# A change to a kernel

A Trainium2 kernel in Tile for eight cores. Each change is traced through the code before it is run; then its result is given, and at the end why.

## The inputs

From the reference program:

~~~python
kernel_name = 'mk_decoder_preln_d1_seqx_r4_38d478'
~~~

The reference program's inputs, by name, type and shape, before any split over the cores:

~~~text
x: bfloat16 [4, 512, 512]
ctx_1024: bfloat16 [4, 512, 256]
L0_attn_W_DKV_w: bfloat16 [128, 512]
L0_attn_W_DKV_b: bfloat16 [128]
L0_attn_W_UK_w: bfloat16 [2048, 128]
L0_attn_W_UK_b: bfloat16 [2048]
L0_attn_W_UV_w: bfloat16 [2048, 128]
L0_attn_W_UV_b: bfloat16 [2048]
L0_attn_W_KR_w: bfloat16 [64, 128]
L0_attn_W_KR_b: bfloat16 [64]
L0_attn_W_DQ_w: bfloat16 [384, 512]
L0_attn_W_DQ_b: bfloat16 [384]
L0_attn_W_UQ_w: bfloat16 [2048, 384]
L0_attn_W_UQ_b: bfloat16 [2048]
L0_attn_W_QR_w: bfloat16 [64, 128]
L0_attn_W_QR_b: bfloat16 [64]
L0_attn_W_O_w: bfloat16 [512, 2048]
L0_attn_W_O_b: bfloat16 [512]
L0_xattn_Wq: bfloat16 [128, 256]
L0_xattn_bq: bfloat16 [128]
L0_xattn_Wk: bfloat16 [128, 256]
L0_xattn_bk: bfloat16 [128]
L0_ffn_router_w: bfloat16 [8, 512]
L0_ffn_wg: bfloat16 [8, 512, 352]
L0_ffn_wu: bfloat16 [8, 512, 352]
L0_ffn_wd: bfloat16 [8, 352, 512]
L0_ffn_sg: bfloat16 [512, 704]
L0_ffn_su: bfloat16 [512, 704]
L0_ffn_sd: bfloat16 [704, 512]
~~~

## The kernel

This version passes the check below.

~~~python
import concourse.bass as bass
import concourse.tile as tile
from concourse import mybir
F32 = mybir.dt.float32
BF = mybir.dt.bfloat16
F16 = mybir.dt.float16
F32R = mybir.dt.float32r
ALU = mybir.AluOpType
ACT = mybir.ActivationFunctionType
AX = mybir.AxisListType
ALL8 = ("core_a", "core_b", "hbm")
BATCH = ("core_a", "core_b")
NH = 16
E, H = 8, 352
HS = 704
def input_shard_spec():
    return {
        "x": (BATCH, None, None),
        "ctx_1024": (BATCH, None, None),
        "L0_attn_W_UV_w": (ALL8, None),
        "L0_attn_W_UV_b": (ALL8,),
        "L0_attn_W_O_w": (None, ALL8),
    }
def kernel(tc, ins, outs):
    nc = tc.nc
    out = outs[0]
    I = {k.replace("L0_attn_", "").replace("L0_xattn_", "x").replace("L0_ffn_", "f"): v for k, v in ins.items()}
    from contextlib import ExitStack
    with ExitStack() as es:
        es.enter_context(nc.allow_non_contiguous_dma(reason="small bias columns"))
        sb = es.enter_context(tc.sbuf_pool(name="sb", bufs=1))
        wk = es.enter_context(tc.sbuf_pool(name="wk", bufs=2))
        ps = es.enter_context(tc.psum_pool(name="ps", bufs=2))
        off_pe = nc.tensor.snap((nc.tensor.partition_id() % 2) * 256)
        half_pl = nc.gpsimd.snap(nc.gpsimd.partition_id() % 2)
        wuq = sb.tile([128, NH, 384], BF, name="wuq", tag="wq")
        wuk = sb.tile([128, NH, 128], BF, name="wuk", tag="wuk")
        wuv = sb.tile([128, 2, 128], BF, name="wuv")
        wo = sb.tile([128, 4, 256], BF, name="wo")
        bq = sb.tile([128, NH], BF, name="bq")
        bv = sb.tile([128, 2], BF, name="bv")
        xraw = sb.tile([128, 4, 512], BF, name="xraw", tag="r4a")
        ctx = sb.tile([128, 4, 256], BF, name="ctx", tag="ctx")
        wdkv = sb.tile([128, 512], BF, name="wdkv")
        wdq = sb.tile([128, 3, 512], BF, name="wdq", tag="wdq")
        xbb = sb.tile([128, 2], BF, name="xbb")
        bo = sb.tile([128, 512], BF, name="bo")
        xwq = sb.tile([128, 256], BF, name="xwq")
        xwk = sb.tile([128, 256], BF, name="xwk")
        rw = sb.tile([8, 512], BF, name="rw")
        def pcol(v):
            return v[:].rearrange("(c p) -> p c", p=128)
        UQ = I["W_UQ_w"][:, :].rearrange("(h p) c -> p h c", p=128)
        UK = I["W_UK_w"][:, :].rearrange("(h p) c -> p h c", p=128)
        X = I["x"][0, :, :].rearrange("(t p) d -> p t d", p=128)
        bcol = sb.tile([128, 8], F32, name="bcol")
        nc.sync.dma_start(out=xraw[:, 0:2], in_=X[:, 0:2])
        nc.sync.dma_start(out=xraw[:, 2:4], in_=X[:, 2:4])
        nc.gpsimd.dma_start(out=bcol[:, 0:1], in_=pcol(I["W_DKV_b"]))
        nc.gpsimd.dma_start(out=bcol[:, 1:4], in_=pcol(I["W_DQ_b"]))
        nc.sync.dma_start(out=wdkv[:], in_=I["W_DKV_w"][:, :])
        nc.sync.dma_start(out=wdq[:], in_=I["W_DQ_w"][:, :].rearrange("(c p) d -> p c d", p=128))
        nc.sync.dma_start(out=wuk[:], in_=UK)
        nc.scalar.dma_start(out=bq[:], in_=pcol(I["W_UQ_b"]))
        nc.sync.dma_start(out=wuq[:, 0:4], in_=UQ[:, 0:4])
        nc.sync.dma_start(out=wo[:], in_=I["W_O_w"][:, :].rearrange("(c p) d -> p c d", p=128))
        nc.sync.dma_start(out=wuv[:], in_=I["W_UV_w"][:, :].rearrange("(h p) c -> p h c", p=128))
        nc.sync.dma_start(out=bv[:], in_=pcol(I["W_UV_b"]))
        nc.sync.dma_start(out=wuq[:, 4:8], in_=UQ[:, 4:8])
        nc.sync.dma_start(out=wuq[:, 8:12], in_=UQ[:, 8:12])
        nc.sync.dma_start(out=wuq[:, 12:16], in_=UQ[:, 12:16])
        nc.sync.dma_start(out=bo[:], in_=I["W_O_b"][:].partition_broadcast(128))
        nc.sync.dma_start(out=ctx[:], in_=I["ctx_1024"][0, :, :].rearrange("(t p) d -> p t d", p=128))
        nc.sync.dma_start(out=xwq[:], in_=I["xWq"][:, :])
        nc.sync.dma_start(out=xwk[:], in_=I["xWk"][:, :])
        nc.sync.dma_start(out=xbb[:, 0:1], in_=pcol(I["xbq"]))
        nc.sync.dma_start(out=xbb[:, 1:2], in_=pcol(I["xbk"]))
        nc.sync.dma_start(out=rw[:], in_=I["frouter_w"][:, :])
        sg = sb.tile([128, 4, HS], BF, name="sg")
        su = sb.tile([128, 4, HS], BF, name="su")
        sd = sb.tile([128, 6, 512], BF, name="sd")
        nc.sync.dma_start(out=sg[:], in_=I["fsg"][:, :].rearrange("(c p) h -> p c h", p=128))
        nc.sync.dma_start(out=su[:], in_=I["fsu"][:, :].rearrange("(c p) h -> p c h", p=128))
        nc.sync.dma_start(out=sd[:, 0:5, :], in_=I["fsd"][0:640, :].rearrange("(c p) d -> p c d", p=128))
        nc.sync.dma_start(out=sd[0:64, 5, :], in_=I["fsd"][640:704, :])
        EW = 2 * 4 * H + 3 * 512
        we = {}
        def load_expert(e, tag):
            w = sb.tile([128, EW], BF, name=f"we{e}", tag=tag)
            nc.sync.dma_start(out=w[:, 0:4 * H].rearrange("p (c h) -> p c h", c=4), in_=I["fwg"][e].rearrange("(c p) h -> p c h", p=128))
            nc.sync.dma_start(out=w[:, 4 * H:8 * H].rearrange("p (c h) -> p c h", c=4), in_=I["fwu"][e].rearrange("(c p) h -> p c h", p=128))
            nc.sync.dma_start(out=w[:, 8 * H:8 * H + 1024].rearrange("p (c d) -> p c d", c=2), in_=I["fwd"][e, 0:256, :].rearrange("(c p) d -> p c d", p=128))
            nc.sync.dma_start(out=w[0:96, 8 * H + 1024:], in_=I["fwd"][e, 256:352, :])
            we[e] = w
        for e in range(E - 1):
            load_expert(e, f"we{e}")
        idf = sb.tile([128, 128], F32, name="idf")
        nc.gpsimd.memset(idf[:], 0.0)
        nc.gpsimd.affine_select(out=idf[:], in_=idf[:], compare_op=ALU.not_equal, fill=1.0, base=0,
                                pattern=[[-1, 128]], channel_multiplier=1)
        idb = sb.tile([128, 128], BF, name="idb")
        nc.vector.tensor_copy(idb[:], idf[:])
        idh = sb.tile([128, 128], F16, name="idh")
        nc.vector.tensor_copy(idh[:], idf[:])
        ones = sb.tile([128, 128], F16, name="ones")
        nc.gpsimd.memset(ones[:], 1.0)
        nhalf = sb.tile([128, 4], F32, name="nhalf")
        nc.gpsimd.memset(nhalf[:], -0.5)
        def p_s():
            return ps.tile([128, 2, 512], F32, name="p_s", tag="s", bufs=2)
        def p_a():
            return ps.tile([128, 512], F32, name="p_a", tag="a", bufs=3)
        def p_t(dt):
            return ps.tile([128, 1024], dt, name="p_t", tag="t", bufs=1)
        mm = nc.tensor.matmul
        G8 = [list(range(8))]
        def ln_stats(srcs, name):
            nt = len(srcs)
            mv = sb.tile([128, nt, 2], F32, name=name + "_mv")
            ve = sb.tile([128, nt], F32, name=name + "_ve")
            rs = sb.tile([128, nt], F32, name=name + "_rs")
            for t, src in enumerate(srcs):
                st = wk.tile([128, 6], F32, name="bnst", bufs=4)
                nc.vector.bn_stats(out=st[:], in_=src)
                nc.vector.bn_aggr(out=mv[:, t, :], in_=st[:])
            nc.vector.tensor_scalar_add(ve[:], mv[:, :, 1], 1e-5)
            nc.gpsimd.tensor_tensor(out=rs[:], in0=ve[:], in1=nhalf[:, 0:nt], op=ALU.pow)
            return mv, rs
        ET = mybir.EngineType
        tiles = {}
        wdkvT = sb.tile([128, 4, 128], F32R, name="wdkvT", tag="wdkvT")
        wdqT = sb.tile([128, 4, 384], F32R, name="wdqT", tag="wdqT")
        xT = sb.tile([128, 4, 512], F32R, name="xT", tag="xT")
        cqT = sb.tile([128, 3, 256], F32R, name="cqT")
        ckvT = sb.tile([128, 512], F32R, name="ckvT")
        ckv = sb.tile([128, 4, 128], F16, name="ckv")
        qbs = sb.tile([128, NH], F32, name="qbs")
        scale = 1.0 / (128.0 ** 0.5)
        def st_wdkvT():
            pt = p_t(BF)
            for c in range(4):
                nc.tensor.transpose(pt[:, c * 128:(c + 1) * 128], wdkv[:, c * 128:(c + 1) * 128], idb[:])
            nc.scalar.copy(wdkvT[:].rearrange("p c k -> p (c k)"), pt[:, 0:512])
        def st_wdqT(g):
            pt = p_t(BF)
            for k in range(2):
                for j in range(3):
                    c = g * 2 + k
                    nc.tensor.transpose(pt[:, (k * 3 + j) * 128:(k * 3 + j + 1) * 128], wdq[:, j, c * 128:(c + 1) * 128], idb[:])
            nc.scalar.copy(wdqT[:, g * 2:g * 2 + 2, :].rearrange("p c k -> p (c k)"), pt[:, 0:768])
        def st_xn(t, mv, rs, mrs, k):
            xn = sb.tile([128, 512], F32, name=f"l1_n{t}", tag=f"xn{t}")
            if t % 2 == 0:
                nc.vector.tensor_scalar(out=xn[:], in0=xraw[:, t, :], scalar1=mv[:, k, 0:1], scalar2=rs[:, k:k + 1],
                                        op0=ALU.subtract, op1=ALU.mult)
            else:
                nc.scalar.activation(xn[:], xraw[:, t, :], ACT.Identity, bias=mrs[:, k:k + 1], scale=rs[:, k:k + 1])
            return xn
        def st_xT(t, xn):
            p = ps.tile([128, 512], F32, name="p_x", tag=("a" if t % 2 == 0 else "s"), bufs=(3 if t % 2 == 0 else 2))
            for c in range(4):
                nc.tensor.transpose(p[:, c * 128:(c + 1) * 128], xn[:, c * 128:(c + 1) * 128], idf[:])
            dst, srcp = xT[:, :, t * 128:(t + 1) * 128], p[:].rearrange("p (c q) -> p c q", c=4)
            if t % 2 == 0:
                nc.vector.tensor_copy(dst, srcp)
            else:
                nc.scalar.copy(dst, srcp)
        def st_cq(j):
            p = p_a()
            for c in range(4):
                mm(p[:, 0:256], lhsT=wdqT[:, c, j * 128:(j + 1) * 128], rhs=xT[:, c, bass.ds(off_pe, 256)], start=(c == 0), stop=(c == 3))
            nc.scalar.activation(cqT[:, j, :], p[:, 0:256], ACT.Identity, bias=bcol[:, 1 + j:2 + j])
        def st_ckv():
            p = ps.tile([128, 512], F32, name="p_x", tag="s", bufs=2)
            for c in range(4):
                mm(p[:], lhsT=wdkvT[:, c, :], rhs=xT[:, c, :], start=(c == 0), stop=(c == 3))
            nc.vector.tensor_scalar_add(ckvT[:], p[:], bcol[:, 0:1])
        def st_ckvn():
            p = ps.tile([128, 512], F32, name="p_x", tag="s", bufs=2)
            for t in range(4):
                nc.tensor.transpose(p[:, t * 128:(t + 1) * 128], ckvT[:, t * 128:(t + 1) * 128].bitcast(F32), idf[:])
            nc.scalar.copy(ckv[:].rearrange("p t k -> p (t k)"), p[:])
        def st_qb():
            p = p_a()
            for h in range(NH):
                mm(p[:, h:h + 1], lhsT=wuk[:, h, :], rhs=bq[:, h:h + 1], start=True, stop=True)
            nc.vector.tensor_scalar_mul(qbs[:], p[:, 0:NH], scale)
        def st_a(h):
            p = p_a()
            for c in range(3):
                mm(p[:, c * 128:(c + 1) * 128], lhsT=wuq[:, h, c * 128:(c + 1) * 128], rhs=wuk[:, h, :], start=True, stop=True)
            tiles["pA", h] = p
        def st_aev(h):
            p = tiles.pop(("pA", h))
            A = wk.tile([128, 384], F32R, name="A", bufs=4)
            if h % 2 == 0:
                nc.vector.tensor_copy(A[:], p[:, 0:384])
            else:
                nc.scalar.copy(A[:], p[:, 0:384])
            tiles["A", h] = A
        ctxT = sb.tile([128, 2, 512], BF, name="ctxT", tag="ctxT")
        xwT = sb.tile([128, 4, 128], BF, name="xwT")
        xqk = sb.tile([128, 2, 512], F32R, name="xqk")
        attT = sb.tile([128, 4, 512], F16, name="attT")
        def st_ctxT():
            nc.vector.tensor_copy(bcol[:, 4:6], xbb[:])
            pt = p_t(BF)
            for c in range(2):
                for t in range(4):
                    nc.tensor.transpose(pt[:, c * 512 + t * 128:c * 512 + (t + 1) * 128], ctx[:, t, c * 128:(c + 1) * 128], idb[:])
            nc.vector.tensor_copy(ctxT[:].rearrange("p c t -> p (c t)"), pt[:])
            pt = p_t(BF)
            for i, w in enumerate((xwq, xwk)):
                for c in range(2):
                    nc.tensor.transpose(pt[:, (i * 2 + c) * 128:(i * 2 + c + 1) * 128], w[:, c * 128:(c + 1) * 128], idb[:])
            nc.scalar.copy(xwT[:].rearrange("p c t -> p (c t)"), pt[:, 0:512])
        def st_xqk(i):
            p = p_a()
            for c in range(2):
                mm(p[:], lhsT=xwT[:, i * 2 + c, :], rhs=ctxT[:, c, :], start=(c == 0), stop=(c == 1))
            nc.scalar.activation(xqk[:, i, :], p[:], ACT.Identity, bias=bcol[:, 4 + i:5 + i])
        def st_xs(g):
            p = p_s()
            for k in range(2):
                m = g * 2 + k
                mm(p[:, k, :], lhsT=xqk[:, 0, m * 128:(m + 1) * 128], rhs=xqk[:, 1, :], start=True, stop=True)
            tiles["xs", g] = p
        def st_xt(g):
            P, _ = tiles.pop(("P", 100 + g))
            pt = p_t(F16)
            for n in range(4):
                for k in range(2):
                    nc.tensor.transpose(pt[:, n * 256 + k * 128:n * 256 + (k + 1) * 128], P[:, k, n * 128:(n + 1) * 128], idh[:])
            tiles["T", 100 + g] = pt
        def st_xev(g):
            pt = tiles.pop(("T", 100 + g))
            nc.vector.tensor_copy(attT[:, :, g * 256:(g + 1) * 256], pt[:].rearrange("p (n q) -> p n q", n=4))
        payB = sb.tile([128, 2 * 512 + 8], F16, name="payB")
        allB = sb.tile([128, 8, 2 * 512 + 8], F16, name="allB", tag="allB")
        woT = sb.tile([128, 2, 512], BF, name="woT", tag="ctx2")
        def st_woT():
            pt = p_t(BF)
            for h in range(2):
                for c in range(4):
                    nc.tensor.transpose(pt[:, h * 512 + c * 128:h * 512 + (c + 1) * 128], wo[:, c, h * 128:(h + 1) * 128], idb[:])
            nc.vector.tensor_copy(woT[:].rearrange("p h o -> p (h o)"), pt[:])
        def st_B(h):
            p = p_a()
            mm(p[:], lhsT=wuv[:, h, :], rhs=woT[:, h, :], start=True, stop=True)
            if h == 0:
                nc.scalar.copy(payB[:, h * 512:(h + 1) * 512], p[:])
            else:
                nc.vector.tensor_copy(payB[:, h * 512:(h + 1) * 512], p[:])
        def st_Bb():
            p = p_a()
            for c in range(4):
                for h in range(2):
                    mm(p[:, c:c + 1], lhsT=woT[:, h, c * 128:(c + 1) * 128], rhs=bv[:, h:h + 1], start=(h == 0), stop=(h == 1))
            nc.vector.tensor_copy(payB[:, 1024:1028], p[:, 0:4])
            nc.vector.tensor_tensor(out=payB[:, 1028:1032], in0=p[:, 0:4], in1=payB[:, 1024:1028], op=ALU.subtract)
        def st_Bsend():
            with tc.collective(replica_groups=G8, shared_outs=[allB[:]], sems=1) as cc:
                (sB,) = cc.sems
                cc.remote_dma_broadcast_einops(allB[:], payB[:], remote_sem=sB, repeat="R p f -> S p R f")
                cc.wait_inc(sB, 16, acquire=[allB[:]])
        obh = sb.tile([128, 2, 4], F16, name="obh")
        def st_obh():
            obs = sb.tile([128, 4], F32, name="obs")
            obp = sb.tile([128, 8, 4], F32, name="obp")
            nc.vector.tensor_tensor(out=obp[:], in0=allB[:, :, 1024:1028], in1=allB[:, :, 1028:1032], op=ALU.add)
            nc.vector.tensor_reduce(out=obs[:], in_=obp[:].rearrange("p r c -> p c r"), axis=AX.X, op=ALU.add)
            nc.vector.tensor_copy(obh[:, 0, :], obs[:])
            nc.vector.tensor_sub(obh[:, 1, :], obs[:], obh[:, 0, :])
        xbs = []
        def st_xb(t):
            xb = sb.tile([128, 512], F32, name=f"xb{t}", tag=f"xn{2 + t}")
            nc.gpsimd.tensor_tensor(out=xb[:], in0=xraw[:, bass.ds(half_pl * 2 + t, 1), :].rearrange("p a d -> p (a d)"), in1=bo[:], op=ALU.add)
            xbs.append(xb)
        UT = sb.tile([128, NH, 256], F16, name="UT", tag="xT")
        def st_q(h):
            p = p_a()
            A = tiles.pop(("A", h))
            for c in range(3):
                mm(p[:, 0:256], lhsT=A[:, c * 128:(c + 1) * 128], rhs=cqT[:, c, :], start=(c == 0), stop=(c == 2))
            qT = wk.tile([128, 256], F32R, name="qT", bufs=4)
            nc.scalar.activation(qT[:], p[:, 0:256], ACT.Identity, bias=qbs[:, h:h + 1], scale=scale)
            tiles["q", h] = qT
        def st_s(h):
            p = p_s()
            qT = tiles.pop(("q", h))
            for t in range(2):
                mm(p[:, t, :], lhsT=qT[:, t * 128:(t + 1) * 128], rhs=ckvT[:], start=True, stop=True)
            tiles["xs", h - 100] = p
        def st_soft(h):
            p = tiles.pop(("xs", h - 100))
            nmx = wk.tile([128, 2], F32, name="nmx", bufs=4)
            nc.vector.tensor_reduce(out=nmx[:], in_=p[:], axis=AX.X, op=ALU.max, negate=True)
            P = wk.tile([128, 2, 512], F16, name="P", bufs=5)
            den = wk.tile([128, 2], F32, name="den", bufs=4)
            for t in range(2):
                nc.scalar.activation(P[:, t, :], p[:, t, :], ACT.Exp, bias=nmx[:, t:t + 1], accum_out=den[:, t:t + 1])
            tiles["P", h] = (P, den)
        def st_norm(h):
            P, den = tiles["P", h]
            rden = wk.tile([128, 2], F32, name="rden", bufs=4)
            nc.vector.reciprocal(rden[:], den[:])
            for t in range(2):
                nc.gpsimd.tensor_scalar(out=P[:, t, :], in0=P[:, t, :], scalar1=rden[:, t:t + 1], scalar2=1.0, op0=ALU.mult, op1=ALU.mult)
        def st_t(h):
            P, _ = tiles.pop(("P", h))
            pt = p_t(F16)
            for n in range(4):
                for t in range(2):
                    nc.tensor.transpose(pt[:, n * 256 + t * 128:n * 256 + (t + 1) * 128], P[:, t, n * 128:(n + 1) * 128], idh[:])
            tiles["T", h] = pt
        def st_ev(h):
            PT = wk.tile([128, 4, 256], F16, name="PT", bufs=3)
            nc.vector.tensor_copy(PT[:].rearrange("p n q -> p (n q)"), tiles.pop(("T", h))[:])
            tiles["PT", h] = PT
        def st_u(h):
            PT = tiles.pop(("PT", h))
            p = p_a()
            for n in range(4):
                mm(p[:, 0:256], lhsT=ckv[:, n, :], rhs=PT[:, n, :], start=(n == 0), stop=(n == 3))
            tiles["U", h] = p
        def st_uev(h):
            nc.scalar.copy(UT[:, h, :], tiles.pop(("U", h))[:, 0:256])
        rwT = sb.tile([128, 4, 8], BF, name="rwT")
        def st_rwT():
            pt = p_t(BF)
            for c in range(4):
                nc.tensor.transpose(pt[:, c * 8:(c + 1) * 8], rw[:, c * 128:(c + 1) * 128], idb[0:8, 0:8])
            nc.scalar.copy(rwT[:].rearrange("p c e -> p (c e)"), pt[:, 0:32])
        x1 = sb.tile([128, 2, 512], F32, name="x1", tag="wdqT")
        x2 = sb.tile([128, 2, 512], F32, name="x2", tag="wuk")
        x1T = sb.tile([128, 4, 256], F16, name="x1T", tag="wdq")
        x2T = sb.tile([128, 4, 256], F16, name="x2T", tag="wdkvT")
        x2n = [None, None]
        pO = {}
        def st_o(t, h0, h1):
            if h0 == 0:
                if t == 0:
                    pO[0] = p_s()
            for h in range(h0, h1):
                r, hl = h // 2, h % 2
                mm(pO[0][:, t, :], lhsT=UT[:, h, t * 128:(t + 1) * 128], rhs=allB[:, r, hl * 512:(hl + 1) * 512], start=(h == 0), stop=False)
            if h1 == NH:
                for k in range(2):
                    for c in range(4):
                        mm(pO[0][:, t, c * 128:(c + 1) * 128], lhsT=obh[:, k, c:c + 1].to_broadcast([128, 128]), rhs=idh[:], start=False, stop=(k == 1 and c == 3))
                nc.vector.tensor_tensor(out=x1[:, t, :], in0=pO[0][:, t, :], in1=xbs[t][:], op=ALU.add)
        def ln_norm(src, t, tag):
            mv, rs = ln_stats([src], f"{tag}_{t}")
            xn = sb.tile([128, 512], F16, name=f"{tag}_n{t}", tag=f"xn{t}")
            nc.vector.tensor_scalar(out=xn[:], in0=src, scalar1=mv[:, 0, 0:1], scalar2=rs[:, 0:1], op0=ALU.subtract, op1=ALU.mult)
            return xn
        def ln_T(xn, t, xnT):
            pt = p_t(F16)
            for c in range(4):
                nc.tensor.transpose(pt[:, c * 128:(c + 1) * 128], xn[:, c * 128:(c + 1) * 128], idh[:])
            nc.scalar.copy(xnT[:, :, t * 128:(t + 1) * 128], pt[:, 0:512].rearrange("p (c q) -> p c q", c=4))
        def st_apply(t):
            p = p_a()
            for n in range(4):
                mm(p[:], lhsT=x1T[:, n, t * 128:(t + 1) * 128], rhs=attT[:, n, :], start=(n == 0), stop=(n == 3))
            nc.vector.tensor_tensor(out=x2[:, t, :], in0=p[:], in1=x1[:, t, :], op=ALU.add)
        with tc.manual_schedule(engines={ET.PE, ET.DVE, ET.Activation, ET.Pool}):
            def warm(n):
                pw = p_a()
                for i in range(n):
                    mm(pw[:, 0:128], lhsT=ones[:], rhs=ones[:], start=True, stop=True)
            warm(40)
            st01 = ln_stats([xraw[:, t, :] for t in (0, 1)], "l10")
            st23 = ln_stats([xraw[:, t, :] for t in (2, 3)], "l11")
            xn = {}
            for g, (mv, rs) in enumerate((st01, st23)):
                mrs = sb.tile([128, 2], F32, name=f"l1_mrs{g}")
                nc.vector.scalar_tensor_tensor(out=mrs[:], in0=mv[:, :, 0], scalar=-1.0, in1=rs[:], op0=ALU.mult, op1=ALU.mult)
                for k in range(2):
                    xn[2 * g + k] = st_xn(2 * g + k, mv, rs, mrs, k)
                if g == 0:
                    st_wdkvT()
                    st_xT(0, xn[0])
                    st_xT(1, xn[1])
            warm(10)
            st_wdqT(0)
            warm(10)
            st_wdqT(1)
            st_xT(2, xn[2])
            st_xT(3, xn[3])
            warm(8)
            st_ckv()
            for j in range(3):
                st_cq(j)
            st_qb()
            for h in range(3):
                st_a(h)
                st_aev(h)
                if h == 0:
                    st_q(0)
            st_ckvn()
            items = list(range(8)) + [100, 101] + list(range(8, NH))
            n_it = len(items)
            def at(j):
                return items[j] if 0 <= j < n_it else None
            heads = list(range(NH))
            nq = na = 0
            na = 3
            nq = 1
            st_q(1)
            nq = 2
            for i in range(n_it + 4):
                it = at(i)
                if it is not None:
                    if it < 100:
                        st_s(it)
                    else:
                        st_xs(it - 100)
                if at(i - 3) is not None:
                    if at(i - 3) < 100:
                        st_t(at(i - 3))
                    else:
                        st_xt(at(i - 3) - 100)
                if at(i - 4) is not None and at(i - 4) < 100:
                    st_u(at(i - 4))
                if it is not None and it < 100 and it + 2 < NH:
                    st_q(it + 2)
                if it is not None and it < 100 and it + 3 < NH:
                    st_a(it + 3)
                if it is not None:
                    st_soft(it)
                if at(i - 1) is not None:
                    st_norm(at(i - 1))
                if at(i - 3) is not None:
                    if at(i - 3) < 100:
                        st_ev(at(i - 3))
                    else:
                        st_xev(at(i - 3) - 100)
                if at(i - 4) is not None and at(i - 4) < 100:
                    st_uev(at(i - 4))
                if it is not None and it < 100 and it + 3 < NH:
                    st_aev(it + 3)
                if i == 0:
                    st_woT()
                if i == 1:
                    st_B(0)
                    st_B(1)
                    st_Bb()
                if i == 2:
                    st_Bsend()
                if i == 5:
                    st_ctxT()
                    st_rwT()
                if i == 6:
                    st_xqk(0)
                if i == 7:
                    st_xqk(1)
                if i == 14:
                    st_xb(0)
                if i == 15:
                    st_xb(1)
                if i == 17:
                    st_obh()
                if i == 18:
                    st_o(0, 0, 6)
                if i == 19:
                    st_o(0, 6, 12)
                if i == 20:
                    st_o(1, 0, 6)
                if i == 21:
                    st_o(0, 12, 15)
            st_o(0, 15, 16)
            a0 = ln_norm(x1[:, 0, :], 0, "l2")
            st_o(1, 6, 16)
            a1 = ln_norm(x1[:, 1, :], 1, "l2")
            ln_T(a0, 0, x1T)
            st_apply(0)
            x2n[0] = ln_norm(x2[:, 0, :], 0, "l3")
            ln_T(a1, 1, x1T)
            st_apply(1)
            x2n[1] = ln_norm(x2[:, 1, :], 1, "l3")
            ln_T(x2n[0], 0, x2T)
            ln_T(x2n[1], 1, x2T)
        load_expert(E - 1, "wq")
        def ew(e):
            w = we[e]
            return (w[:, 0:4 * H].rearrange("p (c h) -> p c h", c=4), w[:, 4 * H:8 * H].rearrange("p (c h) -> p c h", c=4),
                    w[:, 8 * H:].rearrange("p (c d) -> p c d", c=3))
        gate = sb.tile([128, 2, E], F32, name="gate")
        for t in range(2):
            p = p_a()
            for c in range(4):
                mm(p[:, 0:8], lhsT=x2T[:, c, t * 128:(t + 1) * 128], rhs=rwT[:, c, :], start=(c == 0), stop=(c == 3))
            nm = wk.tile([128, 1], F32, name="nm")
            nc.vector.tensor_reduce(out=nm[:], in_=p[:, 0:8], axis=AX.X, op=ALU.max, negate=True)
            ex = wk.tile([128, 8], F32, name="ex")
            sm = wk.tile([128, 1], F32, name="sm")
            nc.scalar.activation(ex[:], p[:, 0:8], ACT.Exp, bias=nm[:], accum_out=sm[:])
            rsm = wk.tile([128, 1], F32, name="rsm")
            nc.vector.reciprocal(rsm[:], sm[:])
            gs = wk.tile([128, 8], F32, name="gs")
            nc.vector.tensor_scalar_mul(gs[:], ex[:], rsm[:])
            top = wk.tile([128, 8], F32, name="top")
            nc.vector.max(out=top[:], in_=gs[:])
            mk = wk.tile([128, 8], F32, name="mk")
            dm = wk.tile([128, 1], F32, name="dm")
            nc.vector.scalar_tensor_tensor(out=mk[:], in0=gs[:], scalar=top[:, 1:2], in1=gs[:], op0=ALU.is_ge, op1=ALU.mult, accum_out=dm[:])
            dm2 = wk.tile([128, 1], F32, name="dm2")
            nc.vector.tensor_scalar_add(dm2[:], dm[:], 1e-20)
            rdm = wk.tile([128, 1], F32, name="rdm")
            nc.vector.reciprocal(rdm[:], dm2[:])
            nc.vector.tensor_scalar_mul(gate[:, t, :], mk[:], rdm[:])
        def ffn_half(wgt, wut, nh, tag):
            chunks = [(o, min(128, nh - o)) for o in range(0, nh, 128)]
            act = wk.tile([128, len(chunks), 256], BF, name="act", tag="act", bufs=2)
            for j, (o, n) in enumerate(chunks):
                p = p_a()
                for i, w in enumerate((wgt, wut)):
                    for c in range(4):
                        mm(p[0:n, i * 256:(i + 1) * 256], lhsT=w[:, c, o:o + n], rhs=x2T[:, c, :], start=(c == 0), stop=(c == 3))
                sl = wk.tile([128, 256], BF, name="sl", bufs=3)
                nc.scalar.activation(sl[0:n, :], p[0:n, 0:256], ACT.Silu)
                nc.vector.tensor_tensor(out=act[0:n, j, :], in0=p[0:n, 256:512], in1=sl[0:n, :], op=ALU.mult)
            return act, chunks
        acc = x2
        a, chunks = ffn_half(sg, su, HS, "sh")
        p = p_s()
        for t in range(2):
            for j, (o, n) in enumerate(chunks):
                mm(p[:, t, :], lhsT=a[0:n, j, t * 128:(t + 1) * 128], rhs=sd[0:n, j, :], start=(j == 0), stop=(j == len(chunks) - 1))
            nc.vector.tensor_tensor(out=acc[:, t, :], in0=p[:, t, :], in1=acc[:, t, :], op=ALU.add)
        res = sb.tile([128, 2, 512], BF, name="res", tag="r4a")
        for e in range(E):
            wge, wue, wde = ew(e)
            a, chunks = ffn_half(wge, wue, H, "ex")
            p = p_s()
            for t in range(2):
                for j, (o, n) in enumerate(chunks):
                    mm(p[:, t, :], lhsT=a[0:n, j, t * 128:(t + 1) * 128], rhs=wde[0:n, j, :], start=(j == 0), stop=(j == len(chunks) - 1))
                dst = res if e == E - 1 else acc
                nc.vector.scalar_tensor_tensor(out=dst[:, t, :], in0=p[:, t, :], scalar=gate[:, t, e:e + 1], in1=acc[:, t, :], op0=ALU.mult, op1=ALU.add)
        every = sb.tile([128, 8, 1024], BF, name="every", tag="allB")
        with tc.collective(replica_groups=G8, shared_outs=[every[:]], sems=1) as cc:
            (s,) = cc.sems
            cc.remote_dma_broadcast_einops(every[:], res[:].rearrange("p t d -> p (t d)"), remote_sem=s, repeat="R p f -> S p R f")
            cc.wait_inc(s, 16, acquire=[every[:]])
        nc.sync.dma_start(out=out[:, :, :].rearrange("b (h t p) d -> p (b h) t d", h=2, t=2),
                          in_=every[:].rearrange("p r (t d) -> p r t d", t=2))
~~~

## The check

Each version is built for the chip and then run in the instruction-level simulator with its race detector on. The run must end, and the outputs must be finite and agree with the reference within bounds. A version can fail by a data race, a semaphore race, a deadlock, NaN or inf, wrong values, a read of memory that it has not written, or a refusal by the build. The simulator fills memory that was never written with NaN and refuses most reads of bytes that still belong to an earlier tile. Tile gives a tile its slot at its first write; tiles of one tag take their slots in the order in which the code first writes them, while other ready work may be reordered; a deadlock over slots is found when the kernel is built. The race detector takes semaphore waits and drains, with what follows from them, as order. Queue order serves between TensorE's matmuls and transposes, except in the row-tile case below; on another engine it does not order a compute instruction's write after an earlier compute instruction's read, whatever the distance. It also counts as data races, when nothing orders them, two engines on one PSUM bank and 32-partition quadrant, reads included; two matmuls from different row tiles of one tiling mode into one bank and quadrant; and two Pool instructions in which different Q7 cores both read or both write the same 16 partitions, the cores being counted from each operand's start partition. A wait on an engine's compute instruction covers its earlier compute instructions. Most reads of SBUF or PSUM bytes last written under another tensor's name are refused, padding included.

## Change 1, to the kernel above

~~~diff
--- before.py
+++ after.py
@@ -60,12 +60,12 @@
         nc.gpsimd.dma_start(out=bcol[:, 1:4], in_=pcol(I["W_DQ_b"]))
         nc.sync.dma_start(out=wdkv[:], in_=I["W_DKV_w"][:, :])
         nc.sync.dma_start(out=wdq[:], in_=I["W_DQ_w"][:, :].rearrange("(c p) d -> p c d", p=128))
+        nc.sync.dma_start(out=wo[:], in_=I["W_O_w"][:, :].rearrange("(c p) d -> p c d", p=128))
+        nc.scalar.dma_start(out=bv[:], in_=pcol(I["W_UV_b"]))
+        nc.sync.dma_start(out=wuv[:], in_=I["W_UV_w"][:, :].rearrange("(h p) c -> p h c", p=128))
         nc.sync.dma_start(out=wuk[:], in_=UK)
         nc.scalar.dma_start(out=bq[:], in_=pcol(I["W_UQ_b"]))
         nc.sync.dma_start(out=wuq[:, 0:4], in_=UQ[:, 0:4])
-        nc.sync.dma_start(out=wo[:], in_=I["W_O_w"][:, :].rearrange("(c p) d -> p c d", p=128))
-        nc.sync.dma_start(out=wuv[:], in_=I["W_UV_w"][:, :].rearrange("(h p) c -> p h c", p=128))
-        nc.sync.dma_start(out=bv[:], in_=pcol(I["W_UV_b"]))
         nc.sync.dma_start(out=wuq[:, 4:8], in_=UQ[:, 4:8])
         nc.sync.dma_start(out=wuq[:, 8:12], in_=UQ[:, 8:12])
         nc.sync.dma_start(out=wuq[:, 12:16], in_=UQ[:, 12:16])
@@ -99,9 +99,7 @@
         nc.gpsimd.affine_select(out=idf[:], in_=idf[:], compare_op=ALU.not_equal, fill=1.0, base=0,
                                 pattern=[[-1, 128]], channel_multiplier=1)
         idb = sb.tile([128, 128], BF, name="idb")
-        nc.vector.tensor_copy(idb[:], idf[:])
         idh = sb.tile([128, 128], F16, name="idh")
-        nc.vector.tensor_copy(idh[:], idf[:])
         ones = sb.tile([128, 128], F16, name="ones")
         nc.gpsimd.memset(ones[:], 1.0)
         nhalf = sb.tile([128, 4], F32, name="nhalf")
@@ -110,6 +108,8 @@
             return ps.tile([128, 2, 512], F32, name="p_s", tag="s", bufs=2)
         def p_a():
             return ps.tile([128, 512], F32, name="p_a", tag="a", bufs=3)
+        def p_ab():
+            return ps.tile([128, 1024], BF, name="p_ab", tag="a", bufs=3)
         def p_t(dt):
             return ps.tile([128, 1024], dt, name="p_t", tag="t", bufs=1)
         mm = nc.tensor.matmul
@@ -142,22 +142,19 @@
                 nc.tensor.transpose(pt[:, c * 128:(c + 1) * 128], wdkv[:, c * 128:(c + 1) * 128], idb[:])
             nc.scalar.copy(wdkvT[:].rearrange("p c k -> p (c k)"), pt[:, 0:512])
         def st_wdqT(g):
-            pt = p_t(BF)
+            pt = ps.tile([128, 2048], BF, name="p_w", tag="s", bufs=2)
             for k in range(2):
                 for j in range(3):
                     c = g * 2 + k
                     nc.tensor.transpose(pt[:, (k * 3 + j) * 128:(k * 3 + j + 1) * 128], wdq[:, j, c * 128:(c + 1) * 128], idb[:])
             nc.scalar.copy(wdqT[:, g * 2:g * 2 + 2, :].rearrange("p c k -> p (c k)"), pt[:, 0:768])
-        def st_xn(t, mv, rs, mrs, k):
+        def st_xn(t, mv, rs, k):
             xn = sb.tile([128, 512], F32, name=f"l1_n{t}", tag=f"xn{t}")
-            if t % 2 == 0:
-                nc.vector.tensor_scalar(out=xn[:], in0=xraw[:, t, :], scalar1=mv[:, k, 0:1], scalar2=rs[:, k:k + 1],
-                                        op0=ALU.subtract, op1=ALU.mult)
-            else:
-                nc.scalar.activation(xn[:], xraw[:, t, :], ACT.Identity, bias=mrs[:, k:k + 1], scale=rs[:, k:k + 1])
+            nc.vector.tensor_scalar(out=xn[:], in0=xraw[:, t, :], scalar1=mv[:, k, 0:1], scalar2=rs[:, k:k + 1],
+                                    op0=ALU.subtract, op1=ALU.mult)
             return xn
         def st_xT(t, xn):
-            p = ps.tile([128, 512], F32, name="p_x", tag=("a" if t % 2 == 0 else "s"), bufs=(3 if t % 2 == 0 else 2))
+            p = p_a()
             for c in range(4):
                 nc.tensor.transpose(p[:, c * 128:(c + 1) * 128], xn[:, c * 128:(c + 1) * 128], idf[:])
             dst, srcp = xT[:, :, t * 128:(t + 1) * 128], p[:].rearrange("p (c q) -> p c q", c=4)
@@ -204,12 +201,12 @@
         attT = sb.tile([128, 4, 512], F16, name="attT")
         def st_ctxT():
             nc.vector.tensor_copy(bcol[:, 4:6], xbb[:])
-            pt = p_t(BF)
+            pt = p_ab()
             for c in range(2):
                 for t in range(4):
                     nc.tensor.transpose(pt[:, c * 512 + t * 128:c * 512 + (t + 1) * 128], ctx[:, t, c * 128:(c + 1) * 128], idb[:])
             nc.vector.tensor_copy(ctxT[:].rearrange("p c t -> p (c t)"), pt[:])
-            pt = p_t(BF)
+            pt = p_ab()
             for i, w in enumerate((xwq, xwk)):
                 for c in range(2):
                     nc.tensor.transpose(pt[:, (i * 2 + c) * 128:(i * 2 + c + 1) * 128], w[:, c * 128:(c + 1) * 128], idb[:])
@@ -327,7 +324,7 @@
             nc.scalar.copy(UT[:, h, :], tiles.pop(("U", h))[:, 0:256])
         rwT = sb.tile([128, 4, 8], BF, name="rwT")
         def st_rwT():
-            pt = p_t(BF)
+            pt = p_ab()
             for c in range(4):
                 nc.tensor.transpose(pt[:, c * 8:(c + 1) * 8], rw[:, c * 128:(c + 1) * 128], idb[0:8, 0:8])
             nc.scalar.copy(rwT[:].rearrange("p c e -> p (c e)"), pt[:, 0:32])
@@ -339,16 +336,15 @@
         pO = {}
         def st_o(t, h0, h1):
             if h0 == 0:
-                if t == 0:
-                    pO[0] = p_s()
+                pO[t] = p_s()
             for h in range(h0, h1):
                 r, hl = h // 2, h % 2
-                mm(pO[0][:, t, :], lhsT=UT[:, h, t * 128:(t + 1) * 128], rhs=allB[:, r, hl * 512:(hl + 1) * 512], start=(h == 0), stop=False)
+                mm(pO[t][:, 0, :], lhsT=UT[:, h, t * 128:(t + 1) * 128], rhs=allB[:, r, hl * 512:(hl + 1) * 512], start=(h == 0), stop=False)
             if h1 == NH:
                 for k in range(2):
                     for c in range(4):
-                        mm(pO[0][:, t, c * 128:(c + 1) * 128], lhsT=obh[:, k, c:c + 1].to_broadcast([128, 128]), rhs=idh[:], start=False, stop=(k == 1 and c == 3))
-                nc.vector.tensor_tensor(out=x1[:, t, :], in0=pO[0][:, t, :], in1=xbs[t][:], op=ALU.add)
+                        mm(pO[t][:, 0, c * 128:(c + 1) * 128], lhsT=obh[:, k, c:c + 1].to_broadcast([128, 128]), rhs=idh[:], start=False, stop=(k == 1 and c == 3))
+                nc.vector.tensor_tensor(out=x1[:, t, :], in0=pO[t][:, 0, :], in1=xbs[t][:], op=ALU.add)
         def ln_norm(src, t, tag):
             mv, rs = ln_stats([src], f"{tag}_{t}")
             xn = sb.tile([128, 512], F16, name=f"{tag}_n{t}", tag=f"xn{t}")
@@ -369,26 +365,23 @@
                 pw = p_a()
                 for i in range(n):
                     mm(pw[:, 0:128], lhsT=ones[:], rhs=ones[:], start=True, stop=True)
-            warm(40)
+            warm(34)
+            nc.vector.tensor_copy(idb[:], idf[:])
+            nc.vector.tensor_copy(idh[:], idf[:])
             st01 = ln_stats([xraw[:, t, :] for t in (0, 1)], "l10")
             st23 = ln_stats([xraw[:, t, :] for t in (2, 3)], "l11")
+            st_wdkvT()
+            st_wdqT(0)
+            st_wdqT(1)
             xn = {}
             for g, (mv, rs) in enumerate((st01, st23)):
-                mrs = sb.tile([128, 2], F32, name=f"l1_mrs{g}")
-                nc.vector.scalar_tensor_tensor(out=mrs[:], in0=mv[:, :, 0], scalar=-1.0, in1=rs[:], op0=ALU.mult, op1=ALU.mult)
                 for k in range(2):
-                    xn[2 * g + k] = st_xn(2 * g + k, mv, rs, mrs, k)
+                    xn[2 * g + k] = st_xn(2 * g + k, mv, rs, k)
+                st_xT(2 * g, xn[2 * g])
+                st_xT(2 * g + 1, xn[2 * g + 1])
                 if g == 0:
-                    st_wdkvT()
-                    st_xT(0, xn[0])
-                    st_xT(1, xn[1])
-            warm(10)
-            st_wdqT(0)
-            warm(10)
-            st_wdqT(1)
-            st_xT(2, xn[2])
-            st_xT(3, xn[3])
-            warm(8)
+                    st_woT()
+                    warm(8)
             st_ckv()
             for j in range(3):
                 st_cq(j)
@@ -396,58 +389,49 @@
             for h in range(3):
                 st_a(h)
                 st_aev(h)
-                if h == 0:
+                if h == 1:
                     st_q(0)
+            st_q(1)
+            st_B(0)
+            st_B(1)
+            st_Bb()
+            st_Bsend()
             st_ckvn()
             items = list(range(8)) + [100, 101] + list(range(8, NH))
             n_it = len(items)
             def at(j):
                 return items[j] if 0 <= j < n_it else None
-            heads = list(range(NH))
-            nq = na = 0
-            na = 3
-            nq = 1
-            st_q(1)
-            nq = 2
             for i in range(n_it + 4):
-                it = at(i)
-                if it is not None:
-                    if it < 100:
-                        st_s(it)
+                it, i1, i3, i4 = at(i), at(i - 1), at(i - 3), at(i - 4)
+                own = it is not None and it < 100
+                if own:
+                    st_s(it)
+                elif it is not None:
+                    st_xs(it - 100)
+                if own and it + 2 < NH:
+                    st_q(it + 2)
+                if i4 is not None:
+                    if i4 < 100:
+                        st_ev(i4)
+                        st_u(i4)
+                        st_uev(i4)
                     else:
-                        st_xs(it - 100)
-                if at(i - 3) is not None:
-                    if at(i - 3) < 100:
-                        st_t(at(i - 3))
+                        st_xev(i4 - 100)
+                if own and it + 3 < NH:
+                    st_a(it + 3)
+                    if (it + 3) % 2 == 1:
+                        st_aev(it + 3)
+                if i3 is not None:
+                    if i3 < 100:
+                        st_t(i3)
                     else:
-                        st_xt(at(i - 3) - 100)
-                if at(i - 4) is not None and at(i - 4) < 100:
-                    st_u(at(i - 4))
-                if it is not None and it < 100 and it + 2 < NH:
-                    st_q(it + 2)
-                if it is not None and it < 100 and it + 3 < NH:
-                    st_a(it + 3)
+                        st_xt(i3 - 100)
                 if it is not None:
                     st_soft(it)
-                if at(i - 1) is not None:
-                    st_norm(at(i - 1))
-                if at(i - 3) is not None:
-                    if at(i - 3) < 100:
-                        st_ev(at(i - 3))
-                    else:
-                        st_xev(at(i - 3) - 100)
-                if at(i - 4) is not None and at(i - 4) < 100:
-                    st_uev(at(i - 4))
-                if it is not None and it < 100 and it + 3 < NH:
+                if i1 is not None:
+                    st_norm(i1)
+                if own and it + 3 < NH and (it + 3) % 2 == 0:
                     st_aev(it + 3)
-                if i == 0:
-                    st_woT()
-                if i == 1:
-                    st_B(0)
-                    st_B(1)
-                    st_Bb()
-                if i == 2:
-                    st_Bsend()
                 if i == 5:
                     st_ctxT()
                     st_rwT()
~~~

### Trace

1. Hunks in order.
   - DMA list: `wo`, `bv`, `wuv` move ahead of `wuk`, and `bv` moves from the sync queue to the scalar queue.
   - Identities: the copies into `idb` and `idh` move after `warm(34)`.
   - `p_ab`: a BF [128, 1024] PSUM tile in tag "a".
   - `st_wdqT`: BF [128, 2048] in tag "s".
   - `st_xn`: always DVE; `mrs` is gone. `st_xT`: always `p_a`.
   - `st_ctxT`, `st_rwT`: `p_ab` instead of `p_t`.
   - `st_o`: `pO[t]`, one `p_s` per t, bank 0 of each.
   - Prologue: new order, with `st_woT` in it. Then `st_q(0)` at h == 1, `st_q(1)`, B, Bb, `st_Bsend`, `st_ckvn`.
   - Loop: `st_ev` moves to i4; `st_aev` is split by parity; the early woT/B/Bsend triggers leave.

2. PSUM space. "s" is 2 × 4 KiB (4 banks), "a" 3 × 2 KiB (3 banks), "t" 1 bank: 8 banks. `p_w` is 2048 × 2 = 4096 B, equal to `p_s`. `p_ab` is 1024 × 2 = 2048 B, one bank. No slot grows. SBUF loses two small `mrs` tiles and gains none.

3. DMA hunk. `bv` is BF [128, 2] from a 256-element shard, the same source as before. The scalar queue may issue a plain copy with no cast (HWDGE in the Trainium skill's DMA page). Its only reader is `st_Bb`, which gets a data dependency on that DMA. `wo` and `wuv` keep shapes and names.

4. Who writes `idb` before the first transpose? PE runs `warm(34)` on `ones` (Pool memset), then `st_wdkvT`. DVE's first instructions in the block are the two copies from `idf`, written by Pool's memset and affine_select. No `idb` or `idh` read precedes them in the code.

5. `st_xn` on DVE for odd t: `scalar1=mv[:, k, 0:1]`, `scalar2=rs[:, k:k + 1]`, both F32 [128, 1]. This computes (x − mean)·rs, which the removed ACT form reached as x·rs − mean·rs. Nothing else reads `mrs`.

6. Prologue slots of tag "a", in order: warm 0, xT0 1, xT1 2, warm 0, xT2 1, xT3 2, cq0 0, cq1 1, cq2 2, qb 0, a0 1, a1 2, q0 0, a2 1, q1 2, B0 0, B1 1, Bb 2, then q2 0. Each reuse waits for an evacuation written earlier on DVE or ACT. The `pw` tiles have no reader, so their release needs only PE. Could a DVE evacuation wait on later PE work? DVE runs stats, xn0, xn1, xT0 copy, woT copy, xn2, xn3, xT2 copy, ckv, qb, aev0, aev2, B1, Bb. PE runs its producers in the same order. No cycle.

7. Prologue slots of tag "s": p_w(0) 0, p_w(1) 1, ckv 0, ckvn 1, s(0) 0. ACT copies `pt[:, 0:768]`; the transposes write (k*3+j)*128 for 0 to 5, which is exactly 768 columns in one bank (1536 B). The written range equals the read range, with unit step and even runs, as the PSUM page of the Trainium skill asks of a 2-byte transpose. Tag "t": wdkvT (ACT copy), woT (DVE copy), then the loop's first transpose.

8. Heads before the loop: `st_q(0)` at h == 1 pops A0, made at h == 0; `qbs` and `cqT` come before. `st_q(1)` pops A1. At i=0, `st_q(2)` pops A2. A has 4 slots: A3 at i=0 takes the fourth, and A4 at i=1 takes A0's, freed by `st_q(0)`. `st_ckvn` still precedes the first `st_u` at i=4.

9. `st_Bsend` now comes before any `st_norm`. `payB` columns 0:512 (ACT), 512:1024 and 1024:1032 (DVE) are all written by the three calls just before it. Could its wait stall an engine that peers need? All eight cores reach it with nothing from the loop required; none of the B work depends on norm. `allB` has no earlier tile in its tag, so there is no earlier local use for a peer's write to overwrite. `payB` is never rewritten. The internals of `tc.collective` are not printed, but its calls are unchanged.

10. Loop, single slot of "t". At i=3, `st_t(0)` writes it. At i=4, `st_ev(0)` reads it, `st_u(0)` uses PT, `st_uev(0)` evacuates, and only then does `st_t(1)` write again. PE's u waits for DVE's ev, which follows the previous trip's DVE work. That DVE work, `st_norm`'s reciprocal, needs the previous softmax's exp on ACT, which waits for neither u nor t of this trip. No cycle.

11. Parity of `st_aev`. i=0: it+3 = 3, odd, an ACT copy before the exps. i=1: 4, even, a DVE copy after the reduce and reciprocal. i=2: `st_q(4)` needs A4, already written in order. Every h gets exactly one eviction, since the two conditions are complementary. At i=8 and 9 (items 100, 101) there is neither q nor a; at i=10, `st_q(10)` uses A10 from it=7 at i=7.

12. Cross items. At i=8, `st_xs(0)` reads `xqk`, written by ACT after i=6 and i=7. At i=11, `st_xt(0)` stores T 100; at i=12, `st_xev(0)` pops it before `st_xt(1)`. At i=13, `st_xev(1)` precedes `st_t(8)`. P has 5 slots; P for index i needs index i−5 released, whose transpose was at trip i−2.

13. `st_ctxT` at i=5 comes after `st_aev(8)`. Its two `p_ab` tiles and the `st_rwT` one take three "a" slots, each evacuated in code order; the reads are full 1024, 512 and 32 columns, all written. The 8-partition transposes use one row position only, so no two row tiles of one mode meet in the bank.

14. The tail. Last trip i=21: i4 is items[17] = 15, so UT[15] is written before `st_o(0, 15, 16)`. At i=18 `st_o(0, 0, 6)`, at i=19 heads 6 to 11, at i=20 `st_o(1, 0, 6)`, at i=21 heads 12 to 14: all evacuated by then. Slots of "s": s(14) at i=16 and s(15) at i=17; pO[0] takes the former, pO[1] the latter, both after their softmax. Does `start=(h == 0)` of t=1 disturb t=0? They lie in different banks. The x1 add of t=0 no longer shares a tile with t=1's accumulation. The FFN's `p_s` waits for pO[0], freed by that add.

15. Other shared tags: `UT` reuses "xT" from i=4, after ckv and cq read `xT`. `st_xb` at i=14 and 15 reuses xn2 and xn3 after `st_xT(2)` and `st_xT(3)`. First-write order holds.

16. Forecast. No fault was found. The riskiest new access is the delayed read of the lone "t" slot; `st_ev(i4)` standing before `st_t(i3)` closes it. The second is the early `st_Bsend`, closed by `st_B(0)`, `st_B(1)`, `st_Bb()` just above it. A pass is expected, with slight doubt over the collective's unseen internals.

Verdict before the run: it passes the check (chance of passing: 90 in 100).

### Result

The version passed the check.

## Why change 1 passed

A near version deadlocked:

~~~text
concourse.bass_interp.DeadlockException: Deadlock detected!
Tile every_1822 (needed by I-1823, InstRemoteDMABroadcastHostgenTriggerAnt from kernel.py::525) is waiting for a slot of tag 'allB' of pool 'sb' (bufs=1); all of that tag's slots are held by allB_210.
Tile p_t_643 (needed by I-644, InstMatmult from kernel.py::205) is waiting for a slot of tag 't' of pool 'ps' (bufs=1); all of that tag's slots are held by p_t_621.
Tile we7_1311 (needed by I-1312, InstDMACopy from kernel.py::90) is waiting for a slot of tag 'wq' of pool 'sb' (bufs=1); all of that tag's slots are held by wuq_107.
[cut]
~~~

From that version to this one:

~~~diff
--- before.py
+++ after.py
@@ -109,4 +109,6 @@
         def p_a():
             return ps.tile([128, 512], F32, name="p_a", tag="a", bufs=3)
+        def p_ab():
+            return ps.tile([128, 1024], BF, name="p_ab", tag="a", bufs=3)
         def p_t(dt):
             return ps.tile([128, 1024], dt, name="p_t", tag="t", bufs=1)
@@ -200,10 +202,10 @@
         def st_ctxT():
             nc.vector.tensor_copy(bcol[:, 4:6], xbb[:])
-            pt = p_t(BF)
+            pt = p_ab()
             for c in range(2):
                 for t in range(4):
                     nc.tensor.transpose(pt[:, c * 512 + t * 128:c * 512 + (t + 1) * 128], ctx[:, t, c * 128:(c + 1) * 128], idb[:])
             nc.vector.tensor_copy(ctxT[:].rearrange("p c t -> p (c t)"), pt[:])
-            pt = p_t(BF)
+            pt = p_ab()
             for i, w in enumerate((xwq, xwk)):
                 for c in range(2):
@@ -323,5 +325,5 @@
         rwT = sb.tile([128, 4, 8], BF, name="rwT")
         def st_rwT():
-            pt = p_t(BF)
+            pt = p_ab()
             for c in range(4):
                 nc.tensor.transpose(pt[:, c * 8:(c + 1) * 8], rw[:, c * 128:(c + 1) * 128], idb[0:8, 0:8])
~~~

The risky place is the single "t" slot, which is now held from one trip to the next. At i=5 `st_t(i3)` writes head 2's transposes into it. They are read only at i=6, by `st_ev(i4)`; between the two, still in i=5, `st_ctxT()` runs.

In the near version `st_ctxT` took `p_t(BF)`. Its transposes on PE need the slot. Its first evacuation, `nc.vector.tensor_copy(ctxT[:]...)`, comes earlier on DVE than `st_ev(2)`, the read that frees the slot. Inside `manual_schedule` DVE keeps code order, so PE waits for DVE and DVE for PE. The message names the slot half of this wait: `p_t_643`, needed by I-644 at line 205, wants tag 't', held by `p_t_621`. The hunk that begins at line 200 with `def st_ctxT():` puts line 205 at its first transpose, and the last `p_t` tile before it in the code is head 2's, from `st_t(2)`. The 'allB' and 'wq' lines likely follow from the stall.

`p_ab()` moves these tiles to tag "a", three slots. Before `st_ctxT` at i=5, `st_uev(1)`, the `st_q(7)` activation and `st_aev(8)` have been written, so the older "a" tiles drain without later work. `st_rwT` moved too; its evacuation is on ACT, so it does not stand ahead of `st_ev(2)` on DVE, and no run shows it left alone on `p_t`.

The passing kernel before the change also used `p_t` here; its `st_ev(at(i - 3))` emptied the slot in the trip that filled it.

The slot rule comes from the message and the check's text.

On a chip. No chip run of this version is shown, and a pass in the simulator leaves that open.

The trace in hindsight. The forecast was right. Step 13 decided it: the two `st_ctxT` tiles and the `st_rwT` tile sit in "a" after `st_aev(8)`. Step 10 correctly followed the "t" slot across trips, i=3 to i=4, but the trace never joined the two by asking what another `p_t` user would do while the slot is held; step 16 credits only `st_ev(i4)` before `st_t(i3)`, which the shown hunks do not touch. The pass settles, for the simulator, the doubt in steps 9 and 16 about the collective's unprinted internals. `cc.wait_inc` itself executes nothing by default and holds back later accesses to `allB`.

To carry over. When a change delays the evacuation of a one-slot PSUM tag into the next loop trip, check every other user of that tag written between fill and evacuation, and whether its own evacuation stands ahead of the freeing read on the same engine.
